# A change to a kernel

A Trainium2 kernel in raw Bass. Each change is traced through the code before it is run; then its result is given, and at the end why.

## The inputs

From the reference program:

~~~python
kernel_name = 'mk_xattn_ffn_d1_seqx_r4_be12e7'
~~~

The reference program's inputs, by name, type and shape:

~~~text
x: float32 [128, 128, 256]
ctx_768: float32 [128, 128, 192]
mask_BxS2_bf1: bool [128, 128]
L0_xattn_Wq: float32 [256, 256]
L0_xattn_Wk: float32 [192, 256]
L0_xattn_Wv: float32 [192, 256]
L0_xattn_Wo: float32 [256, 256]
L0_ffn_Wg: float32 [256, 16]
L0_ffn_bg: float32 [16]
L0_ffn_W1: float32 [16, 256, 1024]
L0_ffn_b1: float32 [16, 1024]
L0_ffn_W2: float32 [16, 1024, 256]
L0_ffn_b2: float32 [16, 256]
~~~

## The kernel

This version passes the check below. Parts that the changes do not touch are left out, as marked.

~~~python
from contextlib import ExitStack
import concourse.bass as bass
from concourse import mybir
F32 = mybir.dt.float32
F32R = mybir.dt.float32r
BF16 = mybir.dt.bfloat16
I32 = mybir.dt.int32
U8 = mybir.dt.uint8
ALU = mybir.AluOpType
ACT = mybir.ActivationFunctionType
AX_X = mybir.AxisListType.X
P = 128
B, S, D = 128, 128, 256
C = 192
CK = C // 2
H, HD = 16, 16
E, HID, CAP = 16, 1024, 1024
G = 4
NG = B // G
T = G * S
NT = B * S
DC = D // P
# ... lines 23 to 28 left out
VW = HD + 1
ROW = D + 4
MC = HID // P
NH = 2 * E
HS = CAP // 2
class Step:
    def __init__(self, c, j=None):
        self.c, self.j = c, j
    def has(self, d, n=NG):
        return self.j is not None or 0 <= self.c + d < n
    def n(self, per, d, k=0):
        const = per * (self.c + d) + k
        return const if self.j is None else self.j * (2 * per) + const
    def half(self, per, d, k=0):
        const = per * ((self.c + d) // 2) + k
        return const if self.j is None else self.j * per + const
    def par(self, d):
        return (self.c + d) % 2
def wait_apart(eng, sem, value):
    eng.wait_ge(sem, value)
    if not isinstance(value, int):
        eng.nop(nofuse=True)
def matmul_split(nc, out, a, b, first, last):
    nc.tensor.matmul(out, a[0], b[0], start=first, stop=False)
    nc.tensor.matmul(out, a[1], b[0], start=False, stop=False)
    return nc.tensor.matmul(out, a[0], b[1], start=False, stop=last)
class Chain:
    def __init__(self, eng, sem, per_loop=0):
        self.eng, self.sem, self.n, self.per_loop, self.j = eng, sem, 0, per_loop, None
    def mark(self, ins):
        ins.then_inc(self.sem, 1)
        self.n += 1
        return self.n
    def wait(self, n, apart=False):
        value = n if self.j is None else self.j * self.per_loop + n
        if apart:
            wait_apart(self.eng, self.sem, value)
        else:
            self.eng.wait_ge(self.sem, value)
    def link(self, ins, apart=False):
        self.wait(self.mark(ins), apart)
# ... lines 70 to 74 left out
def steps(eng, do, chain=None, first=-3, loop=(1, 13), last=NG):
# ... lines 76 to 87 left out
def attention_phase(nc, io, dr, sem):
    with ExitStack() as ctx:
        def sb(name, shape, dt=F32):
            return ctx.enter_context(nc.sbuf_tensor(name, shape, dt))
        def ps(name, shape, dt=F32):
            return ctx.enter_context(nc.psum_tensor(name, shape, dt))
        ident = sb("ident", [P, P])
        before = sb("before", [P, P], BF16)
        ones = sb("ones", [P, P], BF16)
        onesf = sb("onesf", [P, P])
# ... lines 98 to 107 stand in the diff
        exp_scale = sb("exp_scale", [P, B])
        group_scale = [sb(f"group_scale{i}", [P, G]) for i in range(2)]
        empty_row = sb("empty_row", [P, ROW])
# ... lines 111 to 118 stand in the diff
        Ks = [sb(f"Ks{i}", [P, H, T], BF16) for i in range(2)]
        V = [sb(f"V{i}", [P, G, H * VW + 16]) for i in range(2)]
        M = sb("M", [P, G, H])
        Mparts = sb("Mparts", [H, 2, T], BF16)
# ... lines 123 to 129 stand in the diff
        x2T = sb("x2T", [P, DC, T])
        st1 = sb("st1", [P, G, 6])
        ag1 = sb("ag1", [P, G, 2])
# ... lines 133 to 137 left out
        lg = sb("lg", [P, G, E])
        lmax = sb("lmax", [P, G])
        hit = sb("hit", [P, G, E])
        best = sb("best", [P, G])
# ... lines 142 to 153 left out
        psA = [ps(f"psA{i}", [P, T]) for i in range(2)]
        psS1 = [ps(f"psS1{i}", [P, G, S]) for i in range(2)]
        psS2 = [ps(f"psS2{i}", [P, G, S]) for i in range(2)]
        psAV = ps("psAV", [P, G, S])
        psO = ps("psO", [P, T])
        def flat(bank):
            return bank[:].rearrange("p g s -> p (g s)")
# ... lines 161 to 167 stand in the diff
        out_sb = io["out"].rearrange("b s d -> s b d")
        weights_loaded = sem("weights_loaded")
# ... lines 170 to 175 left out
        dve_const = sem("dve_const")
# ... lines 177 to 187 left out
        mT_done, v_done, xT_done, cT_done, qk_done, x2T_done, lg_done, pos_done = (
# ... lines 189 to 200 stand in the diff
        low_ready, rstd1_ready, rstd2_ready = (sem(x) for x in ("low_ready", "rstd1_ready", "rstd2_ready"))
        block = ctx.enter_context(nc.Block())
        @block.sync
# ... lines 204 to 213 stand in the diff
            wait_apart(sp, empty_ready, 1)
            rows = dr["rows"].rearrange("(p r) n -> p r n", p=P)
            sp.dma_start(rows, empty_row[:].rearrange("p (r n) -> p r n", r=1).broadcast_to([P, NT // P, ROW])).then_inc(rows_emptied, 16)
# ... lines 217 to 271 left out
        def _(pool):
# ... lines 273 to 287 left out
            def step(st):
# ... lines 289 to 295 left out
                if st.has(2):
                    for i in range(2 * DC):
                        wait_apart(pool, middle_kept, st.n(2 * DC, 2, i + 1))
                        part, c = parts[i // DC], i % DC
# ... lines 300 to 316 left out
        @block.scalar
# ... lines 318 to 324 stand in the diff
                    act.wait_ge(parts_stored[st.par(1)], st.half(64, 1, 64))
                nc.scalar.copy(parts[i // DC][:, i % DC, 0, :], qk_bank[i]).then_inc(high_kept, 1)
# ... lines 327 to 367 stand in the diff
                        if c == 0 and st.has(-2):
                            act.wait_ge(lg_done, st.n(1, -1))
# ... lines 370 to 376 stand in the diff
                            act.wait_ge(s2_done, st.n(16, 0, 4 * t + k + 1))
                            if k == 0 and (t >= 2 or st.has(-1)):
                                act.wait_ge(av_done, st.n(G, 0, t - 1))
                            if t == 0 and k == 0:
                                act.wait_ge(scale_ready, st.n(1, 0, 1))
                            nc.scalar.activation(
                                PT[t % 2][:, 4 * k:4 * k + 4, :], psS2[k % 2][:], ACT.Exp,
# ... lines 384 to 390 stand in the diff
                            on_turned_back(st, 0, t - 2)
                    if t >= 1 and st.has(0):
                        act.wait_ge(av_done, st.n(G, 0, t))
                        nc.scalar.copy(OT[:], psAV[:]).then_inc(ot_kept, 1)
            steps(act, step)
        @block.vector
        def _(dve):
# ... lines 398 to 409 left out
            chain.link(nc.vector.tensor_copy(PT[0][:, 0, :], mask8))
            nc.vector.tensor_scalar(maskrow[:], PT[0][:, 0, :], 1.0, BIG, ALU.subtract, ALU.mult).then_inc(maskrow_ready, 1)
            chain.link(nc.vector.tensor_reduce(anyrow[:], PT[0][:, 0, :], AX_X, ALU.max))
# ... lines 413 to 423 stand in the diff
            nc.vector.tensor_copy(exp_scale[:], psS2[0][:, 0, :]).then_inc(any_spread, 1)
            dve.wait_ge(any_spread, 2)
            def invert(st, d, b):
                dve.wait_ge(o_turned, st.n(G, d, b + 1))
                return chain.mark(nc.vector.reciprocal(inv[:], psO[:].rearrange("p (h w) -> p h w", w=32)[:, :, HD]))
            def norm(st, d, b, inverted):
                chain.wait(inverted)
                nc.vector.tensor_tensor(On[:], psO[:].rearrange("p (h w) -> p h w", w=32)[:, :, 0:HD],
                                        inv[:].rearrange("p (h w) -> p h w", w=1).broadcast_to([P, H, HD]),
                                        ALU.mult).then_inc(norm_done, 1)
            def add_residual(st, d, b):
                p = st.par(d)
# ... lines 436 to 442 stand in the diff
            def maxima(st, t, k):
                if st.has(1) and t < G:
                    dve.wait_ge(s1_done, st.n(16, 1, 4 * t + k + 1))
                    if t == 0 and k == 0 and st.has(0):
                        dve.wait_ge(mT_done, st.n(1, 1))
                    nc.vector.tensor_reduce(M[:, t, 4 * k:4 * k + 4], psS1[k % 2][:], AX_X, ALU.max).then_inc(max_done, 1)
            def leave_rest(st, i):
                dve.wait_ge(high_kept, st.n(4, 2, i + 1))
                if i >= 2 or st.has(1):
# ... lines 452 to 457 stand in the diff
                return a[:].rearrange("p (g e) -> p g e", e=1).broadcast_to([P, G, E])
            def step(st):
                p1, p3 = st.par(-1), st.par(3)
                route = st.has(-1)
                if st.has(0):
                    if st.has(-2):
                        wait_apart(dve, exp_done, st.n(16, -1))
                    nc.vector.tensor_copy(group_scale[st.par(0)][:], exp_scale[:, bass.ds(st.n(G, 0), G)]).then_inc(scale_ready, 1)
# ... lines 466 to 485 stand in the diff
                        dve.wait_ge(x2T_done, st.n(2, -1))
                    for b in range(G):
# ... lines 488 to 594 stand in the diff
                        dve.wait_ge(xT_done, st.n(2, 3))
                    for b in range(G):
                        last = normalise(xn[:, b, :], x_in[p3][:, b, :], ag1[:, b, 0:1], rstd1[:, b:b + 1])
# ... lines 598 to 607 left out
        def _(pe):
            pe.wait_ge(any_ready, 1)
            nc.tensor.matmul(psS2[0][:, 0, :], onesf[:], PT[0][:, 1, :], start=True, stop=True).then_inc(any_spread, 1)
            pe.wait_ge(dve_const, 1)
# ... lines 612 to 644 stand in the diff
                    last = nc.tensor.transpose(bank[0:cols, b * P:(b + 1) * P], src[:, b, at:at + cols], ident[:])
                last.then_inc(done, 1)
# ... lines 647 to 652 stand in the diff
                        last = nc.tensor.transpose(psA[0][0:H, b * P:(b + 1) * P], M[:, b, :], ident[:])
                    last.then_inc(mT_done, 1)
                if st.has(-1):
                    turn_on(st, -1, G - 2)
                if st.has(1):
# ... lines 658 to 709 stand in the diff
# ... lines 710 to 720 left out
            def scores_by_key(st, t, k):
                if not st.has(0) or t == G:
                    return
                if t == 0 and k == 0:
                    pe.wait_ge(mrows_loaded[st.par(0)], st.half(32, 0, 32))
                if t == 0 and k < 2 and st.has(2):
                    pe.wait_ge(rest_ready, st.n(4, 2, 1 + 2 * k))
                elif t or k >= 2 or st.has(-1):
                    pe.wait_ge(exp_done, st.n(16, 0, 4 * t + k - 1))
                p, r = st.par(0), KROWS + 3
                for i in range(4):
                    h = 4 * k + i
                    last = nc.tensor.matmul(psS2[k % 2][:, i, :], Ks[p][0:r, h, t * S:(t + 1) * S],
                                            Qs[p][0:r, h, t * S:(t + 1) * S], start=True, stop=True)
                last.then_inc(s2_done, 1)
            def scores_by_query(st, t, k):
                if not st.has(1) or t == G:
# ... lines 738 to 747 stand in the diff
                    pe.wait_ge(max_done, st.n(16, 1, 4 * t + k - 1))
                p, r = st.par(1), KROWS + 1
                for i in range(4):
                    h = 4 * k + i
                    last = nc.tensor.matmul(psS1[k % 2][:, i, :], Qs[p][0:r, h, t * S:(t + 1) * S],
                                            Ks[p][0:r, h, t * S:(t + 1) * S], start=True, stop=True)
                last.then_inc(s1_done, 1)
            def weigh_values(st, t, k):
# ... lines 756 to 760 left out
                if k == 0 and (t >= 2 or st.has(-1)):
                    pe.wait_ge(ot_kept, st.n(G, 0, t - 1))
# ... lines 763 to 766 left out
                if k == 3:
# ... lines 768 to 778 stand in the diff
                        positions(st)
                    scores_by_key(st, t, 1)
# ... lines 781 to 784 left out
                    if result and t < G:
                        turn_on(st, 0, t - 2)
                    scores_by_query(st, t, 2)
# ... lines 788 to 795 stand in the diff
        def sb(name, shape, dt=F32):
            return ctx.enter_context(nc.sbuf_tensor(name, shape, dt))
        def ps(name, shape, dt=F32):
            return ctx.enter_context(nc.psum_tensor(name, shape, dt))
        NS = HS // P
        ident = sb("ident2", [P, P])
# ... lines 802 to 806 left out
        w1 = [[sb(f"w1_{n}{i}", [P, DC, HID], F32R) for n in ("high", "low")] for i in range(2)]
        w2 = [[sb(f"w2_{n}{i}", [P, MC, D], F32R) for n in ("high", "low")] for i in range(2)]
        b2 = [sb(f"b2_{i}", [P, D]) for i in range(2)]
        rows = [sb(f"rows{i}", [P, NS, ROW]) for i in range(2)]
        ids = [sb(f"ids{i}", [P, NS], I32) for i in range(2)]
        xe = sb("xe", [P, NS, D])
        xeT = [[sb(f"xeT_{n}{i}", [P, DC, HS], F32R) for n in ("high", "low")] for i in range(2)]
        hf = [sb(f"hf{i}", [P, HS]) for i in range(2)]
        h = [sb(f"h_{n}", [P, MC, HS], F32R) for n in ("high", "low")]
# ... lines 816 to 822 left out
        rows_loaded = [sem(f"rows_loaded{i}") for i in range(2)]
# ... lines 824 to 828 left out
        xe_ready, xeT_done, xeT_high_ready, xeT_ready, h_done, hf_kept, h_high_ready, h_ready = (
            sem(x) for x in ("xe_ready", "xeT_done", "xeT_high_ready", "xeT_ready", "h_done", "hf_kept",
                             "h_high_ready", "h_ready"))
# ... lines 832 to 834 left out
        class Half(Step):
            def n(self, per, d, k=0):
                const = per * (self.c + d) + k
                return const if self.j is None else self.j * (4 * per) + const
            def half(self, per, d, k=0):
                const = per * ((self.c + d) // 2) + k
                return const if self.j is None else self.j * (2 * per) + const
# ... lines 842 to 858 left out
        def _(sp):
# ... lines 860 to 882 left out
            for p in range(2):
                wait_apart(sp, scattered[p], 16 * NS * NH // 2)
        @block.gpsimd
        def _(pool):
            nc.gpsimd.memset(ident[:], 0.0).then_inc(ident_zero, 1)
            wait_apart(pool, ident_zero, 1)
# ... lines 889 to 903 stand in the diff
                    for s in range(NS):
# ... lines 905 to 950 left out
        def _(dve):
# ... lines 952 to 954 left out
            def low(part, whole, high):
                return nc.vector.tensor_tensor(part, whole, high.bitcast(F32), ALU.subtract)
# ... lines 957 to 968 left out
            def low_of_xe(st, d):
                p = st.par(d)
                for c in range(DC):
                    dve.wait_ge(xeT_high_ready, st.n(2, d, c + 1))
                    low(xeT[p][1][:, c, :], psT[c][:], xeT[p][0][:, c, :]).then_inc(xeT_ready, 1)
            for i in range(4):
                low_of_weights(Half(0), 0, i)
            def do(st):
                if st.has(1, NH):
                    p = st.par(1)
# ... lines 979 to 988 stand in the diff
                    p = st.par(0)
                    if st.has(-2, NH):
                        dve.wait_ge(scattered[p], st.half(16 * NS, 0))
# ... lines 992 to 1041 left out
def build(nc, io):
    dr = {
        "rows": nc.dram_tensor("rows_dram", [NT, ROW], F32, kind="Internal").ap(),
        "qparts": nc.dram_tensor("qparts_dram", [2, 3, D, T], BF16, kind="Internal").ap(),
        "kparts": nc.dram_tensor("kparts_dram", [2, 3, D, T], BF16, kind="Internal").ap(),
        "maskrow": nc.dram_tensor("maskrow_dram", [B, S], BF16, kind="Internal").ap(),
    }
    with ExitStack() as ctx:
        def sem(name):
            return ctx.enter_context(nc.semaphore(name))
# ... lines 1052 to 1059 left out
    arrays, io = {}, {}
# ... lines 1061 to 1065 left out
        io[name] = nc.dram_tensor(f"in_{name}", a.shape, _mybir.dt.from_np(a.dtype), kind="ExternalInput").ap()
    io["out"] = nc.dram_tensor("out_dram", (B, S, D), F32, kind="ExternalOutput").ap()
    build(nc, io)
    result = _run(nc, [arrays], core_ids=[0])
    return result.results[0]["out_dram"]
~~~

## The check

Each version is built for the chip and then run in the instruction-level simulator with its race detector on. The run must end, and the outputs must be finite and agree with the reference within bounds. A version can fail by a data race, a semaphore race, a deadlock, NaN or inf, wrong values, a read of memory that it has not written, or a refusal by the build. The simulator fills memory that was never written with NaN and refuses most reads of bytes that still belong to an earlier tile.

## Change 1, to the kernel above

~~~diff
--- before.py
+++ after.py
@@ -98,10 +98,10 @@
         half_neg = sb("half_neg", [P, G])
         first_e = sb("first_e", [P, E])
         gate_bias = sb("gate_bias", [P, E])
-        wq = sb("wq", [P, DC, D])
-        wk = sb("wk", [CK, 2, D])
-        wv = sb("wv", [CK, 2, D])
-        wo = sb("wo", [P, DC, D])
+        wq = [sb(f"wq_{n}", [P, DC, D], F32R) for n in ("high", "low")]
+        wk = [sb(f"wk_{n}", [CK, 2, D], F32R) for n in ("high", "low")]
+        wv = [sb(f"wv_{n}", [CK, 2, D], F32R) for n in ("high", "low")]
+        wo = [sb(f"wo_{n}", [P, DC, D], F32R) for n in ("high", "low")]
         wg = sb("wg", [P, DC, P])
         maskrow = sb("maskrow", [B, S], BF16)
         anyrow = sb("anyrow", [B, 1])
@@ -111,8 +111,8 @@
         x_in = [sb(f"x_in{i}", [P, G, D]) for i in range(2)]
         c_in = [sb(f"c_in{i}", [P, G, C]) for i in range(2)]
         xn = sb("xn", [P, G, D])
-        xT = sb("xT", [P, DC, T])
-        cT = [sb(f"cT{i}", [CK, 2, T]) for i in range(2)]
+        xT = [sb(f"xT_{n}", [P, DC, T], F32R) for n in ("high", "low")]
+        cT = [[sb(f"cT_{n}{i}", [CK, 2, T], F32R) for n in ("high", "low")] for i in range(2)]
         parts = [sb(f"parts{i}", [P, DC, 3, T], BF16) for i in range(2)]
         rest = [sb(f"rest{i}", [P, T]) for i in range(2)]
         Qs = [sb(f"Qs{i}", [P, H, T], BF16) for i in range(2)]
@@ -123,7 +123,7 @@
         PT = [sb(f"PT{i}", [P, H, S]) for i in range(2)]
         OT = sb("OT", [P, G, S])
         On = sb("On", [P, H, HD])
-        OnT = sb("OnT", [P, DC, S])
+        OnT = [sb(f"OnT_{n}", [P, DC, S], F32R) for n in ("high", "low")]
         inv = sb("inv", [P, H])
         xr = [sb(f"xr{i}", [P, G, ROW]) for i in range(2)]
         xn2 = sb("xn2", [P, G, D])
@@ -161,7 +161,8 @@
         v_bank = (psA[1][:], flat(psS1[0]))
         xT_bank = (flat(psS1[1]), flat(psS2[0]))
         cT_bank = (flat(psS2[1]), psA[0][:])
-        x2T_bank = (psA[1][:], flat(psS1[0]))
+        x2T_bank = (psA[1][:], psO[:])
+        result_bank = (psA[0], psA[0], psO, psO)
         qk_bank = (flat(psS2[0]), flat(psS1[1]), flat(psS2[1]), psA[0][:])
         x2d = io["x"].rearrange("b s d -> s b d")
         c2d = io["ctx_768"].rearrange("b s d -> s b d")
@@ -189,12 +190,13 @@
             sem(x) for x in ("mT_done", "v_done", "xT_done", "cT_done", "qk_done", "x2T_done", "lg_done", "pos_done"))
         s1_done, s2_done, av_done, o_turned, on_turned, wo_done = (
             sem(x) for x in ("s1_done", "s2_done", "av_done", "o_turned", "on_turned", "wo_done"))
-        v_kept, xT_kept, cT_kept, high_kept, middle_kept, x2T_kept, exp_done, ot_kept, onT_kept, expl_done = (
-            sem(x) for x in ("v_kept", "xT_kept", "cT_kept", "high_kept", "middle_kept", "x2T_kept", "exp_done", "ot_kept",
-                             "onT_kept", "expl_done"))
+        v_kept, high_kept, middle_kept, x2T_kept, exp_done, ot_kept, expl_done = (
+            sem(x) for x in ("v_kept", "high_kept", "middle_kept", "x2T_kept", "exp_done", "ot_kept", "expl_done"))
+        xT_high_kept, cT_high_kept, onT_high_kept = (sem(x) for x in ("xT_high_kept", "cT_high_kept", "onT_high_kept"))
         xn_ready, xn2_ready, stats1, rest_ready, max_done, mparts_ready, norm_done, x1_done, stats2, lg_kept, oh_ready, route_ready, pos_kept = (
             sem(x) for x in ("xn_ready", "xn2_ready", "stats1", "rest_ready", "max_done", "mparts_ready", "norm_done", "x1_done", "stats2",
                              "lg_kept", "oh_ready", "route_ready", "pos_kept"))
+        xT_ready, cT_ready, onT_ready = (sem(x) for x in ("xT_ready", "cT_ready", "onT_ready"))
         scale_ready = sem("scale_ready")
         dve_chain = sem("dve_chain")
         pool_chain = sem("pool_chain")
@@ -204,10 +206,9 @@
         def _(sp):
             sp.dma_start(x_in[0][:], x2d[:, 0:G, :]).then_inc(x_loaded[0], 16)
             sp.dma_start(c_in[0][:], c2d[:, 0:G, :]).then_inc(c_loaded[0], 16)
-            sp.dma_start(xT[:, :, 0:D], io["L0_xattn_Wq"].rearrange("(c p) n -> p c n", p=P)).then_inc(weights_loaded, 16)
-            sp.dma_start(cT[0][:, :, 0:D], io["L0_xattn_Wk"].rearrange("(c p) n -> p c n", p=CK)).then_inc(weights_loaded, 16)
-            sp.dma_start(wv[:], io["L0_xattn_Wv"].rearrange("(c p) n -> p c n", p=CK)).then_inc(weights_loaded, 16)
-            sp.dma_start(wo[:], io["L0_xattn_Wo"].rearrange("(c p) n -> p c n", p=P)).then_inc(weights_loaded, 16)
+            for staged, name, rows in ((xn[:, 0:2, :], "L0_xattn_Wq", P), (xn2[0:CK, 0:2, :], "L0_xattn_Wk", CK),
+                                       (xn[0:CK, 2:4, :], "L0_xattn_Wv", CK), (xn2[:, 2:4, :], "L0_xattn_Wo", P)):
+                sp.dma_start(staged, io[name].rearrange("(c p) n -> p c n", p=rows)).then_inc(weights_loaded, 16)
             sp.dma_start(gate_bias[:], io["L0_ffn_bg"].rearrange("(a n) -> a n", a=1).broadcast_to([P, E])).then_inc(weights_loaded, 16)
             sp.dma_start(lg[:, 0:DC, :], io["L0_ffn_Wg"].rearrange("(c p) n -> p c n", p=P)).then_inc(weights_loaded, 16)
             sp.dma_start(M[:, :, :].rearrange("p g h -> p (g h)").bitcast(U8)[:, 0:S], io["mask_BxS2_bf1"]).then_inc(mask_loaded, 16)
@@ -318,7 +319,7 @@
         def _(act):
             def on_turned_back(st, d, b):
                 act.wait_ge(on_turned, st.n(G, d, b + 1))
-                nc.scalar.copy(OnT[:].rearrange("p c s -> p (c s)"), psO[:, 0:D]).then_inc(onT_kept, 1)
+                nc.scalar.copy(OnT[0][:].rearrange("p c s -> p (c s)"), result_bank[b][:, 0:D]).then_inc(onT_high_kept, 1)
             def high(st, i):
                 act.wait_ge(qk_done, st.n(4, 2, i + 1))
                 if i == 0 and st.has(1):
@@ -327,41 +328,45 @@
             def middle(st, i):
                 act.wait_ge(rest_ready, st.n(4, 2, i + 1))
                 nc.scalar.copy(parts[i // DC][:, i % DC, 1, :], rest[i % 2][:]).then_inc(middle_kept, 1)
+            def keep_values(st, i):
+                act.wait_ge(v_done, st.n(2, 1, i + 1))
+                if i == 0 and st.has(-1):
+                    act.wait_ge(av_done, st.n(G, 0))
+                if i == 0:
+                    act.wait_ge(dve_const, 1)
+                dst = V[st.par(1)][:, 2 * i:2 * i + 2, 0:H * VW].rearrange("p b (h w) -> p b h w", w=VW)
+                for b in range(2):
+                    last = nc.scalar.copy(dst[:, b, :, 0:HD], v_bank[i][:, b * D:(b + 1) * D].rearrange("p (h w) -> p h w", w=HD))
+                last.then_inc(v_kept, 1)
+            def high_of_x(st, c):
+                act.wait_ge(xT_done, st.n(2, 2, c + 1))
+                if c == 0 and st.has(1):
+                    act.wait_ge(qk_done, st.n(4, 2))
+                nc.scalar.copy(xT[0][:, c, :], xT_bank[c]).then_inc(xT_high_kept, 1)
+            def high_of_c(st, c):
+                act.wait_ge(cT_done, st.n(2, 2, c + 1))
+                nc.scalar.copy(cT[st.par(2)][0][:, c, :], cT_bank[c][0:CK, :]).then_inc(cT_high_kept, 1)
             def step(st):
                 if st.has(-1):
                     on_turned_back(st, -1, G - 2)
                 if st.has(1):
-                    p = st.par(1)
-                    for i in range(2):
-                        act.wait_ge(v_done, st.n(2, 1, i + 1))
-                        if i == 0 and st.has(-1):
-                            act.wait_ge(av_done, st.n(G, 0))
-                        if i == 0:
-                            act.wait_ge(dve_const, 1)
-                        dst = V[p][:, 2 * i:2 * i + 2, 0:H * VW].rearrange("p b (h w) -> p b h w", w=VW)
-                        for b in range(2):
-                            last = nc.scalar.copy(dst[:, b, :, 0:HD], v_bank[i][:, b * D:(b + 1) * D].rearrange("p (h w) -> p h w", w=HD))
-                        last.then_inc(v_kept, 1)
-                if st.has(2):
-                    for c in range(DC):
-                        act.wait_ge(xT_done, st.n(2, 2, c + 1))
-                        if c == 0:
-                            act.wait_ge(dve_const, 1)
-                            if st.has(1):
-                                act.wait_ge(qk_done, st.n(4, 2))
-                        nc.scalar.copy(xT[:, c, :], xT_bank[c]).then_inc(xT_kept, 1)
+                    keep_values(st, 0)
+                if st.has(2):
+                    high_of_x(st, 0)
+                    high_of_x(st, 1)
+                    high_of_c(st, 0)
+                if st.has(1):
+                    keep_values(st, 1)
                 if st.has(-1):
                     on_turned_back(st, -1, G - 1)
                 if st.has(2):
-                    p = st.par(2)
-                    for c in range(2):
-                        act.wait_ge(cT_done, st.n(2, 2, c + 1))
-                        nc.scalar.copy(cT[p][:, c, :], cT_bank[c][0:CK, :]).then_inc(cT_kept, 1)
+                    high_of_c(st, 1)
                     high(st, 0)
                     high(st, 1)
                     middle(st, 0)
                     high(st, 2)
                     middle(st, 1)
+                    high(st, 3)
                 if st.has(-1):
                     for c in range(DC):
                         act.wait_ge(x2T_done, st.n(2, -1, c + 1))
@@ -370,7 +375,6 @@
                         nc.scalar.copy(x2T[:, c, :], x2T_bank[c]).then_inc(x2T_kept, 1)
                 if st.has(2):
                     middle(st, 2)
-                    high(st, 3)
                 for t in range(G + 1):
                     for k in range(4):
                         if st.has(0) and t < G:
@@ -384,7 +388,7 @@
                                 scale=group_scale[st.par(0)][:, t:t + 1]).then_inc(exp_done, 1)
                         if t == 0 and k == 0 and st.has(2):
                             middle(st, 3)
-                        if t == 1 and k == 1 and st.has(-1):
+                        if t == 2 and k == 1 and st.has(-1):
                             act.wait_ge(oh_ready, st.n(1, 0))
                             nc.scalar.activation(expl[:], lg[:], ACT.Exp).then_inc(expl_done, 1)
                         if k == 2 and 2 <= t < G and st.has(0):
@@ -413,11 +417,20 @@
             dve.wait_ge(pool_const2, 2)
             nc.vector.tensor_scalar(PT[0][:, 1, :], ident[:], anyrow[:, 0:1], SCALE, ALU.mult, ALU.mult).then_inc(any_ready, 1)
             dve.wait_ge(weights_loaded, 96)
-            for c in range(DC):
-                nc.vector.tensor_copy(wq[:, c, :].rearrange("p (d h) -> p d h", h=H),
-                                      xT[:, c, 0:D].rearrange("p (h d) -> p d h", d=HD))
-                nc.vector.tensor_copy(wk[:, c, :].rearrange("p (d h) -> p d h", h=H),
-                                      cT[0][:, c, 0:D].rearrange("p (h d) -> p d h", d=HD))
+            weights = ((wq, xn[:, 0:2, :], True), (wk, xn2[0:CK, 0:2, :], True), (wv, xn[0:CK, 2:4, :], False),
+                       (wo, xn2[:, 2:4, :], False))
+            def ordered(w, permute):
+                return w.rearrange("p (h d) -> p d h", d=HD) if permute else w
+            def blocks(w, permute):
+                return w.rearrange("p (d h) -> p d h", h=H) if permute else w
+            for w, staged, permute in weights:
+                for c in range(2):
+                    last = nc.vector.tensor_copy(blocks(w[0][:, c, :], permute), ordered(staged[:, c, :], permute))
+            chain.link(last)
+            for w, staged, permute in weights:
+                for c in range(2):
+                    nc.vector.tensor_tensor(blocks(w[1][:, c, :], permute), ordered(staged[:, c, :], permute),
+                                            blocks(w[0][:, c, :].bitcast(F32), permute), ALU.subtract)
             chain.link(nc.vector.tensor_copy(wg[:, :, 0:E], lg[:, 0:DC, :]))
             dve.sem_inc(dve_const, 1)
             dve.wait_ge(any_spread, 1)
@@ -436,7 +449,7 @@
                 dve.wait_ge(wo_done, st.n(G, d, b + 1))
                 if b == 0:
                     dve.wait_ge(xr_loaded[p], st.half(16, d, 16))
-                nc.vector.tensor_tensor(xr[p][:, b, 0:D], psO[:, 0:D], xr[p][:, b, 0:D], ALU.add).then_inc(x1_done, 1)
+                nc.vector.tensor_tensor(xr[p][:, b, 0:D], result_bank[b][:, D:2 * D], xr[p][:, b, 0:D], ALU.add).then_inc(x1_done, 1)
             def stats_of_x1(st, d, b):
                 dve.wait_ge(x1_done, st.n(G, d, b + 1))
                 return chain.mark(nc.vector.bn_stats(st2[:, b, :], xr[st.par(d)][:, b, 0:D]))
@@ -452,6 +465,19 @@
                     dve.wait_ge(low_ready, st.n(4, 2, i - 1))
                 nc.vector.tensor_tensor(rest[i % 2][:], qk_bank[i], parts[i // DC][:, i % DC, 0, :],
                                         ALU.subtract).then_inc(rest_ready, 1)
+            def low(part, whole, high):
+                return nc.vector.tensor_tensor(part, whole, high.bitcast(F32), ALU.subtract)
+            def low_of_x(st, c):
+                dve.wait_ge(xT_high_kept, st.n(2, 2, c + 1))
+                low(xT[1][:, c, :], xT_bank[c], xT[0][:, c, :]).then_inc(xT_ready, 1)
+            def low_of_c(st, c):
+                dve.wait_ge(cT_high_kept, st.n(2, 2, c + 1))
+                a = cT[st.par(2)]
+                low(a[1][:, c, :], cT_bank[c][0:CK, :], a[0][:, c, :]).then_inc(cT_ready, 1)
+            def low_of_on(st, d, b):
+                dve.wait_ge(onT_high_kept, st.n(G, d, b + 1))
+                low(OnT[1][:].rearrange("p c s -> p (c s)"), result_bank[b][:, 0:D],
+                    OnT[0][:].rearrange("p c s -> p (c s)")).then_inc(onT_ready, 1)
             def normalise(out, x, mean, rstd):
                 return nc.vector.tensor_scalar(out, x, mean, rstd, ALU.subtract, ALU.mult)
             def spread(a):
@@ -466,20 +492,36 @@
                     dve.wait_ge(mT_done, st.n(1, 0, 1))
                     if st.has(-1):
                         dve.wait_ge(mrows_loaded[st.par(-1)], st.half(32, -1, 32))
-                    chain.link(nc.vector.tensor_scalar(Mparts[:, 0, :], psA[0][0:H, :], -1.0, None, ALU.mult))
+                    n = chain.mark(nc.vector.tensor_scalar(Mparts[:, 0, :], psA[0][0:H, :], -1.0, None, ALU.mult))
+                if st.has(-1):
+                    low_of_on(st, -1, G - 2)
+                if st.has(0):
+                    chain.wait(n)
                     nc.vector.scalar_tensor_tensor(out=Mparts[:, 1, :], in0=psA[0][0:H, :], scalar=-1.0,
                                                    in1=Mparts[:, 0, :], op0=ALU.mult, op1=ALU.subtract).then_inc(mparts_ready, 1)
+                if st.has(2):
+                    low_of_x(st, 0)
                 if st.has(-1):
                     add_residual(st, -1, G - 2)
+                if st.has(2):
+                    low_of_x(st, 1)
+                    low_of_c(st, 0)
+                if st.has(-1):
+                    n = invert(st, -1, G - 1)
                     stats_of_x1(st, -1, G - 2)
-                    norm(st, -1, G - 1, invert(st, -1, G - 1))
+                    norm(st, -1, G - 1, n)
+                    low_of_on(st, -1, G - 1)
+                if st.has(2):
+                    low_of_c(st, 1)
+                    leave_rest(st, 0)
+                if st.has(-1):
                     add_residual(st, -1, G - 1)
                     chain.wait(stats_of_x1(st, -1, G - 1), apart=True)
                     for b in range(G):
                         last = nc.vector.bn_aggr(ag2[:, b, :], st2[:, b, :])
                     last.then_inc(stats2, 1)
                 if st.has(2):
-                    leave_rest(st, 0)
+                    leave_rest(st, 1)
                 if st.has(-1):
                     dve.wait_ge(rstd2_ready, st.n(1, 0))
                     if st.has(-2):
@@ -488,107 +530,110 @@
                         last = normalise(xn2[:, b, :], xr[p1][:, b, 0:D], xr[p1][:, b, D + 2:D + 3], xr[p1][:, b, D + 3:D + 4])
                     last.then_inc(xn2_ready, 1)
                 if st.has(2):
-                    leave_rest(st, 1)
                     leave_rest(st, 2)
                     leave_rest(st, 3)
-                if route:
-                    dve.wait_ge(lg_done, st.n(1, 0))
-                    nc.vector.tensor_tensor(lg[:], psA[1][:].rearrange("p (g e) -> p g e", e=P)[:, :, 0:E],
-                                            gate_bias[:].rearrange("p (g e) -> p g e", g=1).broadcast_to([P, G, E]),
-                                            ALU.add).then_inc(lg_kept, 1)
-                maxima(st, 0, 0)
-                if route:
-                    dve.wait_ge(lg_kept, st.n(1, 0))
-                    n = chain.mark(nc.vector.tensor_reduce(lmax[:], lg[:], AX_X, ALU.max))
-                maxima(st, 0, 1)
-                if route:
-                    chain.wait(n)
-                    n = chain.mark(nc.vector.tensor_tensor(hit[:], lg[:], spread(lmax), ALU.is_equal))
-                maxima(st, 0, 2)
-                if route:
-                    chain.wait(n)
-                    n = chain.mark(nc.vector.tensor_tensor(
-                        hit[:], hit[:], first_e[:].rearrange("p (g e) -> p g e", g=1).broadcast_to([P, G, E]), ALU.mult))
-                maxima(st, 0, 3)
-                if route:
-                    chain.wait(n)
-                    n = chain.mark(nc.vector.tensor_reduce(best[:], hit[:], AX_X, ALU.max))
                 def stats_of_x(t):
                     if st.has(3):
                         if t == 0:
                             dve.wait_ge(x_loaded[p3], st.half(16, 3, 16))
                         return chain.mark(nc.vector.bn_stats(st1[:, t, :], x_in[p3][:, t, :]))
+                maxima(st, 0, 0)
+                maxima(st, 0, 1)
+                if route:
+                    dve.wait_ge(lg_done, st.n(1, 0))
+                    nc.vector.tensor_tensor(lg[:], psA[1][:].rearrange("p (g e) -> p g e", e=P)[:, :, 0:E],
+                                            gate_bias[:].rearrange("p (g e) -> p g e", g=1).broadcast_to([P, G, E]),
+                                            ALU.add).then_inc(lg_kept, 1)
+                maxima(st, 0, 2)
+                if route:
+                    dve.wait_ge(lg_kept, st.n(1, 0))
+                    n = chain.mark(nc.vector.tensor_reduce(lmax[:], lg[:], AX_X, ALU.max))
+                maxima(st, 0, 3)
+                if route:
+                    chain.wait(n)
+                    n = chain.mark(nc.vector.tensor_tensor(hit[:], lg[:], spread(lmax), ALU.is_equal))
                 stats_of_x(0)
                 maxima(st, 1, 0)
+                if route:
+                    chain.wait(n)
+                    n = chain.mark(nc.vector.tensor_tensor(
+                        hit[:], hit[:], first_e[:].rearrange("p (g e) -> p g e", g=1).broadcast_to([P, G, E]), ALU.mult))
+                maxima(st, 1, 1)
+                if route:
+                    chain.wait(n)
+                    n = chain.mark(nc.vector.tensor_reduce(best[:], hit[:], AX_X, ALU.max))
+                maxima(st, 1, 2)
                 if route:
                     chain.wait(n)
                     n = chain.mark(nc.vector.tensor_tensor(onehot[:], hit[:], spread(best), ALU.is_equal))
                     nc.vector.tensor_tensor(lg[:], lg[:], spread(lmax), ALU.subtract).then_inc(oh_ready, 1)
-                maxima(st, 1, 1)
+                stats_of_x(1)
+                maxima(st, 1, 3)
                 if route:
                     chain.wait(n)
                     n = chain.mark(nc.vector.tensor_reduce(count[:], onehot[:].rearrange("p g e -> p e g"), AX_X, ALU.add))
-                maxima(st, 1, 2)
+                maxima(st, 2, 0)
+                if st.has(0):
+                    m = invert(st, 0, 0)
+                stats_of_x(2)
+                if st.has(0):
+                    norm(st, 0, 0, m)
+                maxima(st, 2, 1)
                 if route:
                     chain.wait(n)
                     counted = chain.mark(nc.vector.tensor_tensor(seenf[:], seenf[:], count[:], ALU.add))
-                maxima(st, 1, 3)
-                stats_of_x(1)
-                maxima(st, 2, 0)
-                if st.has(0):
-                    n = invert(st, 0, 0)
-                stats_of_x(2)
-                if st.has(0):
-                    norm(st, 0, 0, n)
-                maxima(st, 2, 1)
+                maxima(st, 2, 2)
+                if st.has(0):
+                    low_of_on(st, 0, 0)
+                maxima(st, 2, 3)
                 if route:
                     dve.wait_ge(pos_done, st.n(1, 0))
                     nc.vector.tensor_tensor(posx[:], psA[1][:, 0:G * E].rearrange("p (g e) -> p g e", e=E), onehot[:],
                                             ALU.mult).then_inc(pos_kept, 1)
                     chain.wait(counted)
                     nc.vector.tensor_copy(seen[:], seenf[:])
-                maxima(st, 2, 2)
+                maxima(st, 3, 0)
+                if st.has(0):
+                    m = invert(st, 0, 1)
+                all_stats = stats_of_x(3)
+                if st.has(0):
+                    norm(st, 0, 1, m)
+                    add_residual(st, 0, 0)
+                maxima(st, 3, 1)
                 if route:
                     dve.wait_ge(pos_kept, st.n(1, 0))
                     n = chain.mark(nc.vector.tensor_reduce(pos[:], posx[:], AX_X, ALU.add))
                     m = chain.mark(nc.vector.tensor_scalar(slotf[:], best[:], -float(CAP), float(CAP * E), ALU.mult, ALU.add))
-                maxima(st, 2, 3)
+                if st.has(3):
+                    chain.wait(all_stats, apart=True)
+                    for b in range(G):
+                        last = nc.vector.bn_aggr(ag1[:, b, :], st1[:, b, :])
+                    last.then_inc(stats1, 1)
+                if st.has(0):
+                    stats_of_x1(st, 0, 0)
+                maxima(st, 3, 2)
                 if route:
                     chain.wait(m)
                     nc.vector.tensor_scalar(over[:], pos[:], float(CAP), NOWHERE, ALU.is_ge, ALU.mult)
                     n = chain.mark(nc.vector.tensor_tensor(slotf[:], slotf[:], pos[:], ALU.add))
                 if st.has(0):
-                    add_residual(st, 0, 0)
-                maxima(st, 3, 0)
-                if st.has(0):
-                    m = invert(st, 0, 1)
-                all_stats = stats_of_x(3)
-                if st.has(0):
-                    norm(st, 0, 1, m)
-                maxima(st, 3, 1)
-                if st.has(3):
-                    if st.j is None or st.has(3):
-                        chain.wait(all_stats, apart=True)
-                    for b in range(G):
-                        last = nc.vector.bn_aggr(ag1[:, b, :], st1[:, b, :])
-                    last.then_inc(stats1, 1)
-                if st.has(0):
-                    stats_of_x1(st, 0, 0)
+                    low_of_on(st, 0, 1)
+                maxima(st, 3, 3)
                 if route:
                     chain.wait(n)
                     nc.vector.tensor_tensor(sloti[p1][:], slotf[:], over[:], ALU.add)
                     dve.wait_ge(expl_done, st.n(1, 0))
                     n = chain.mark(nc.vector.tensor_reduce(esum[:], expl[:], AX_X, ALU.add))
-                maxima(st, 3, 2)
+                if st.has(0):
+                    m = invert(st, 0, 2)
                 if route:
                     chain.wait(n)
                     nc.vector.reciprocal(xr[p1][:, :, D], esum[:])
                     nc.vector.tensor_copy(xr[p1][:, :, D + 1], token[:])
                     nc.vector.tensor_scalar(token[:], token[:], float(T), None, ALU.add).then_inc(route_ready, 1)
-                maxima(st, 3, 3)
-                if st.has(0):
+                if st.has(0):
+                    norm(st, 0, 2, m)
                     add_residual(st, 0, 1)
-                    norm(st, 0, 2, invert(st, 0, 2))
                 if st.has(3):
                     dve.wait_ge(rstd1_ready, st.n(1, 4))
                     if st.has(2):
@@ -612,33 +657,42 @@
             pe.wait_ge(any_spread, 2)
             def turn_o(st, d, b):
                 pe.wait_ge(ot_kept, st.n(G, d, b + 1))
-                if b >= 1 or st.has(d - 1):
+                if b == G - 1:
                     pe.wait_ge(x1_done, st.n(G, d, b))
+                elif b >= 1:
+                    pe.wait_ge(norm_done, st.n(G, d, b))
                 for g in range(4):
                     last = nc.tensor.transpose(psO[:, g * P:(g + 1) * P], OT[:, g, :], ident[:])
                 last.then_inc(o_turned, 1)
             def turn_on(st, d, b):
                 pe.wait_ge(norm_done, st.n(G, d, b + 1))
+                if b == 0 and st.has(2):
+                    pe.wait_ge(rest_ready, st.n(4, 2, 4))
                 for c in range(DC):
-                    last = nc.tensor.transpose(psO[:, c * P:(c + 1) * P], On[:, c * 8:(c + 1) * 8, :].rearrange("p h w -> p (h w)"), ident[:])
+                    last = nc.tensor.transpose(result_bank[b][:, c * P:(c + 1) * P],
+                                               On[:, c * 8:(c + 1) * 8, :].rearrange("p h w -> p (h w)"), ident[:])
                 last.then_inc(on_turned, 1)
             def project(st, d, b):
-                pe.wait_ge(onT_kept, st.n(G, d, b + 1))
+                pe.wait_ge(onT_ready, st.n(G, d, b + 1))
+                if b == 1:
+                    pe.wait_ge(x1_done, st.n(G, d, b))
                 for c in range(DC):
-                    last = nc.tensor.matmul(psO[:, 0:D], OnT[:, c, :], wo[:, c, :], start=(c == 0), stop=(c == DC - 1))
+                    last = matmul_split(nc, result_bank[b][:, D:2 * D], [a[:, c, :] for a in OnT],
+                                        [w[:, c, :] for w in wo], c == 0, c == DC - 1)
                 last.then_inc(wo_done, 1)
             def queries_keys(st, i):
                 w, a = ((wq, xT), (wk, cT[st.par(2)]))[i // DC]
                 m = (i % DC) * P
                 for c in range(2):
-                    last = nc.tensor.matmul(qk_bank[i], w[:, c, m:m + P], a[:, c, :], start=(c == 0), stop=(c == 1))
+                    last = matmul_split(nc, qk_bank[i], [part[:, c, m:m + P] for part in w],
+                                        [part[:, c, :] for part in a], c == 0, c == 1)
                 last.then_inc(qk_done, 1)
             def values(st, i):
                 for b in range(2):
                     for c in range(2):
                         at = (2 * i + b) * S
-                        last = nc.tensor.matmul(v_bank[i][:, b * D:(b + 1) * D], cT[st.par(1)][:, c, at:at + S], wv[:, c, :],
-                                                start=(c == 0), stop=(c == 1))
+                        last = matmul_split(nc, v_bank[i][:, b * D:(b + 1) * D], [a[:, c, at:at + S] for a in cT[st.par(1)]],
+                                            [w[:, c, :] for w in wv], c == 0, c == 1)
                 last.then_inc(v_done, 1)
             def turn(bank, src, cols, at, done):
                 for b in range(G):
@@ -647,6 +701,8 @@
             def between_scores(st):
                 if st.has(1):
                     pe.wait_ge(rest_ready, st.n(4, 2))
+                if st.has(-1):
+                    pe.wait_ge(x1_done, st.n(G, -1, 2))
                 if st.has(0):
                     pe.wait_ge(max_done, st.n(16, 1))
                     for b in range(G):
@@ -658,52 +714,52 @@
                     if st.has(-2):
                         pe.wait_ge(pos_kept, st.n(1, -1))
                     values(st, 0)
-                if st.has(-1):
-                    project(st, -1, G - 2)
-                if st.has(1):
-                    values(st, 1)
-                if st.has(-1):
-                    turn_o(st, -1, G - 1)
                 if st.has(2):
                     pe.wait_ge(xn_ready, st.n(1, 2, 1))
                     turn(xT_bank[0], xn, P, 0, xT_done)
+                if st.has(-1):
+                    project(st, -1, G - 2)
+                if st.has(2):
+                    p = st.par(2)
                     if st.has(-1):
                         pe.wait_ge(exp_done, st.n(16, 0))
                     turn(xT_bank[1], xn, P, P, xT_done)
-                if st.has(-1):
-                    turn_on(st, -1, G - 1)
-                if st.has(2):
-                    p = st.par(2)
                     pe.wait_ge(c_loaded[p], st.half(16, 2, 16))
                     turn(cT_bank[0], c_in[p], CK, 0, cT_done)
+                if st.has(-1):
+                    turn_o(st, -1, G - 1)
+                if st.has(1):
+                    values(st, 1)
+                if st.has(-1):
+                    turn_on(st, -1, G - 1)
+                if st.has(2):
                     if st.has(0):
                         pe.wait_ge(mparts_ready, st.n(1, 0, 1))
                     turn(cT_bank[1], c_in[p], CK, CK, cT_done)
+                    pe.wait_ge(xT_ready, st.n(2, 2, 2))
+                    queries_keys(st, 0)
                 if st.has(-1):
                     project(st, -1, G - 1)
                 if st.has(2):
-                    pe.wait_ge(xT_kept, st.n(2, 2, 2))
-                    queries_keys(st, 0)
                     queries_keys(st, 1)
-                    pe.wait_ge(cT_kept, st.n(2, 2, 2))
+                    pe.wait_ge(cT_ready, st.n(2, 2, 2))
                     queries_keys(st, 2)
+                    queries_keys(st, 3)
                 if st.has(-1):
                     pe.wait_ge(xn2_ready, st.n(1, 0))
                     if st.has(1):
-                        pe.wait_ge(v_kept, st.n(2, 1, 2))
+                        pe.wait_ge(v_kept, st.n(2, 1, 1))
                     elif st.has(-2):
                         pe.wait_ge(pos_kept, st.n(1, -1))
                     turn(x2T_bank[0], xn2, P, 0, x2T_done)
                     turn(x2T_bank[1], xn2, P, P, x2T_done)
-                if st.has(2):
-                    queries_keys(st, 3)
-                if st.has(-1):
-                    pe.wait_ge(x2T_kept, st.n(2, 0))
-                    for b in range(G):
-                        for c in range(DC):
-                            last = nc.tensor.matmul(psA[1][:, b * P:(b + 1) * P], x2T[:, c, b * P:(b + 1) * P], wg[:, c, :],
-                                                    start=(c == 0), stop=(c == DC - 1))
-                    last.then_inc(lg_done, 1)
+            def gate_scores(st):
+                pe.wait_ge(x2T_kept, st.n(2, 0))
+                for b in range(G):
+                    for c in range(DC):
+                        last = nc.tensor.matmul(psA[1][:, b * P:(b + 1) * P], x2T[:, c, b * P:(b + 1) * P], wg[:, c, :],
+                                                start=(c == 0), stop=(c == DC - 1))
+                last.then_inc(lg_done, 1)
             def positions(st):
                 pe.wait_ge(oh_ready, st.n(1, 0))
                 if st.has(-2):
@@ -738,10 +794,7 @@
                     return
                 if t == 0 and k == 0:
                     pe.wait_ge(stack_loaded[st.par(1)], st.half(160, 1, 160))
-                    if st.has(-1):
-                        pe.wait_ge(x2T_kept, st.n(2, 0))
-                    else:
-                        pe.wait_ge(v_kept, st.n(2, 1, 2))
+                    pe.wait_ge(v_kept, st.n(2, 1, 2))
                 elif t == 0 and k == 1 and st.has(2):
                     pe.wait_ge(rest_ready, st.n(4, 2, 2))
                 elif t or k >= 2:
@@ -768,11 +821,18 @@
                     last.then_inc(av_done, 1)
             def step(st):
                 between_scores(st)
-                for t in range(G + 1):
+                for k in range(4):
+                    if k == 2 and st.has(-1):
+                        gate_scores(st)
+                    scores_by_key(st, 0, k)
+                    scores_by_query(st, 0, k)
+                for t in range(1, G + 1):
                     result = st.has(0) and t >= 2
                     scores_by_key(st, t, 0)
                     scores_by_query(st, t, 0)
                     weigh_values(st, t, 0)
+                    if result and t >= 3:
+                        project(st, 0, t - 3)
                     if result:
                         turn_o(st, 0, t - 2)
                     if t == 2 and st.has(-1):
@@ -788,8 +848,6 @@
                     scores_by_key(st, t, 3)
                     weigh_values(st, t, 3)
                     scores_by_query(st, t, 3)
-                    if result and t < G:
-                        project(st, 0, t - 2)
             steps(pe, step)
 def expert_phase(nc, io, dr, sem):
     with ExitStack() as ctx:
@@ -889,15 +947,6 @@
             nc.gpsimd.affine_select(out=ident[:], in_=ident[:], compare_op=ALU.not_equal, fill=1.0, base=0,
                                     pattern=[[-1, P]], channel_multiplier=1).then_inc(ident_ready, 1)
             def do(st):
-                if st.has(1, NH):
-                    p = st.par(1)
-                    wait_apart(pool, rows_loaded[p], st.half(16, 1, 16))
-                    if st.has(0, NH):
-                        wait_apart(pool, xeT_done, st.n(2, 1))
-                    for s in range(NS):
-                        last = nc.gpsimd.tensor_scalar(xe[:, s, :], rows[p][:, s, 0:D], rows[p][:, s, D + 2:D + 3],
-                                                       rows[p][:, s, D + 3:D + 4], ALU.subtract, ALU.mult)
-                    last.then_inc(xe_ready, 1)
                 if st.has(0, NH):
                     p = st.par(0)
                     wait_apart(pool, out_ready, st.n(1, 0, 1))
@@ -979,10 +1028,20 @@
                     if st.has(-1, NH):
                         wait_apart(dve, h_high_ready, st.n(MC, 0))
                     nc.vector.tensor_copy(bias[p][:], b1T[:, bass.ds(st.expert(MC, 1), MC)]).then_inc(bias_ready, 1)
-                if st.has(0, NH):
-                    for m in range(MC):
+                for m in range(MC):
+                    if st.has(0, NH):
                         dve.wait_ge(h_high_ready, st.n(MC, 0, m + 1))
                         low(h[1][:, m, :], hf[m % 2][:], h[0][:, m, :]).then_inc(h_ready, 1)
+                    if st.has(1, NH) and m >= MC - NS:
+                        s = m - (MC - NS)
+                        if s == 0:
+                            dve.wait_ge(rows_loaded[p], st.half(16, 1, 16))
+                            if st.has(0, NH):
+                                dve.wait_ge(xeT_done, st.n(2, 1))
+                        last = nc.vector.tensor_scalar(xe[:, s, :], rows[p][:, s, 0:D], rows[p][:, s, D + 2:D + 3],
+                                                       rows[p][:, s, D + 3:D + 4], ALU.subtract, ALU.mult)
+                        if s == NS - 1:
+                            last.then_inc(xe_ready, 1)
                 if st.has(1, NH):
                     low_of_xe(st, 1)
                 if st.has(0, NH):
~~~

### Trace

1. Hunks in order.
- Tiles: wq, wk, wv, wo, xT, cT, OnT become F32R high/low pairs.
- Banks: x2T_bank[1] moves from psS1[0] to psO. New result_bank = (psA[0], psA[0], psO, psO).
- Semaphores: *_kept splits into *_high_kept (ACT) and *_ready (DVE).
- SP: the weights are staged in xn and xn2.
- ACT: high copies, reordered step, expl moved to t == 2.
- DVE: weight split, low_of_x/c/on, reordered routing.
- PE: new waits in turn_o, turn_on and project; matmul_split; gate_scores moved into t = 0; project moved earlier.
- Expert phase: the xe normalisation moves from Pool to DVE.

2. SBUF growth per partition: wq, wk, wv and wo +2048 B each = 8192; xT +4096; cT 2×4096 = 8192; OnT +1024. The sum is 21504 B.
Printed tiles before the change: Qs, Ks 65536; PT 16384; parts 12288; V 9216; x_in 8192; c_in 6144; xn, xn2, xT, x2T 16384; cT 8192; rest 4096; xr 8320; weights 9216; OT, On, OnT 4096; Mparts 2048; small tiles about 5000. That is about 175 KB, and 196.6 KB after the change. The Trainium skill, "SBUF — State Buffer", gives about 208 KiB (212992 B) usable. The omitted tiles look like routing scalars, so the margin is roughly 16 KB.

3. Weight staging. DVE reads xn and xn2 after `weights_loaded, 96`; 4+2 DMAs × 16 = 96 still holds. The low pass follows `chain.link(last)`. The `wg` copy is linked after it, before `dve_const`, which PE awaits. Later writers of xn and xn2 are DVE normalise instructions, behind that link. Slices xn[:,0:2] and xn[0:CK,2:4] are disjoint. Every staged byte read was loaded.

4. Chain count per loop. New marks: Mparts goes from `link` to `mark` plus `wait` (one mark as before). invert and stats_of_x1 keep their numbers, and the routing marks are only moved. `chain.wait(n)` after Mparts runs only under has(0), where n was set. The value that per_loop gets for this chain is not printed.

5. psA[0] through step c:
- M transposes: after `x1_done, n(G,-1,2)`, which covers add_residual(b=1) of the previous group reading result_bank[1]. low_of_on(1) precedes it through onT_ready → project → wo_done.
- Mparts reads, then cT_bank[1] after `mparts_ready`.
- queries_keys(3) writes qk_bank[3] after `cT_ready, n(2,2,2)`, when both readers are done.
- turn_on(b=0) waits `rest_ready, n(4,2,4)`. Without has(2) but with has(0) (c = 30, 31) the last reader is Mparts. turn_on waits norm_done, which DVE posts later in its own order than mparts_ready; no explicit wait on that semaphore is printed.
- turn_on(b=1) at t=3 follows project(0) on PE. DVE's add_residual(0) reads psA[0][:, D:2D] while turn_on(1) writes [:, 0:D]: could these collide? turn_on(1) waits norm_done for b=1. DVE order is `norm(st, 0, 1, m)` then `add_residual(st, 0, 0)`. So norm_done(1) fires and releases both PE's transposes into psA[0] and DVE's read of psA[0].

6. Following that suspicion with c = 0.
- PE at t=3: project(0,0) posts wo_done = 1; turn_o(1) waits ot_kept ≥ 2 and norm_done ≥ 1; o_turned = 2.
- DVE: invert(1), stats, norm(1) posts norm_done = 2. add_residual(0) waits only wo_done ≥ 1 and xr_loaded, then reads psA[0] columns 256–511.
- PE: `if result and t < G: turn_on(st, 0, t - 2)` gives b=1. It waits `norm_done` ≥ 2; the rest_ready wait applies only to b == 0. It then writes psA[0] columns 0–255.
- The x1_done wait for b == 1 stands in project, which comes at t=4, too late. turn_o waits x1_done only for b == G−1.
- PE instructions between turn_o and turn_on: scores_by_key(3,1) waits exp_done; the unprinted lines 781–784 presumably hold score and weigh calls. scores_by_query(3,1) waits max_done n(16,1,12), which is maxima(2,3), posted before add_residual(0). The printed order puts scores_by_query(3,2) after turn_on, and it waits n(16,1,13), maxima(3,0), also earlier.
Nothing printed orders the read against the write. psA[0] is [P, 512] fp32, exactly one bank, all four quadrants. The Trainium skill, "PSUM — Partial Sum Buffer", states that two engines on one bank × quadrant collide even on disjoint columns. The bytes differ; the bank does not.

7. psO. b=2 at t=4: turn_o(2) waits norm_done for b=1, the last reader. Next step: turn_on(2) after its norm, ACT high, DVE low, project(2) after onT_ready, add_residual(2), turn_o(3) after `x1_done` n(G,-1,3), turn_on(3), project(3). The x2T transposes wait xn2_ready, which follows stats2 and add_residual(3). turn_o(0) of the next group has no wait of its own on `x1_done` or `norm_done`, yet gate_scores waited `x2T_kept, n(2,0)` earlier on PE. At c=0 psO has no earlier user. These accesses are ordered.

8. OnT reuse. ACT writes OnT[0] for b after on_turned, and PE issued project(b−1) before turn_on(b) in every case: project(0) at t=3 before turn_on(1); project(1) at t=4 before turn_on(2); project(2) before turn_on(3). The matmuls complete in program order, so on_turned covers the earlier reads.

9. Other banks in between_scores.
- xT_bank[1] = psS2[0] and cT_bank[0] = psS2[1] are written after exp_done n(16,0).
- queries_keys(0,1) come after xT_ready 2, and (2) after cT_ready 2.
- values(1) writes psS1[0], whose maxima are covered by max_done n(16,1). scores_by_query(0,0) waits v_kept 2.
- x2T_bank[0] = psA[1] waits v_kept 1 under has(1), for the copy of values(0).
- gate_scores and positions share psA[1]; positions waits oh_ready, which follows lg_kept.

10. Deadlock check, start of a step.
- PE turn_on(2) → ACT → DVE low_of_on(2) → project(2), placed after values(0) and the first x transpose.
- ACT high_of_c(0) needs cT_done 1, issued after project(2). DVE low_of_x(0) comes after low_of_on(2), so no cycle forms.
- DVE norm(3) needs turn_o(3), which needs add_residual(2), earlier on DVE.
- DVE low_of_c(1) needs the cT[1] transpose, after turn_on(3).
- leave_rest(0) needs qk 1; project(3) needs low_of_on(3), already done.
- gate_scores at k=2 needs x2T_kept; ACT posts it before the exps. DVE's lg wait follows maxima(0,1), whose scores precede gate_scores.
- positions at t=2 needs oh_ready, posted after maxima(1,2). ACT's expl at t=2, k=1 has the same need.
No cycle appears.

11. Expert phase. xe is written by DVE after `rows_loaded` and `xeT_done`; xe_ready is posted once per half at s = 3 (m = 7), the same count as before. `p` is set under has(1). PE's wait on xe_ready and its position relative to h_ready are not printed.

12. Weighing. Space and the F32R operands appear buildable, so the build should go through. The fault found is the unordered pair in psA[0]: add_residual(0) reading against turn_on(1) writing, both released by norm(1), from step c = 0 onward. It lacks an ordering edge on every schedule. It escapes only if the detector tracks bytes rather than banks, or if lines 781–784 carry a later wait. The forecast is a PSUM bank conflict.

Verdict before the run: it fails with a data race (chance of passing: 30 in 100).

### Result

The version failed with a data race.

~~~text
PsumBankConflict: PSUM bank conflict (core 0): PE WRITE(psA0) and the earlier DVE READ(psA0) both use PSUM bank 0, partitions 0-31, and nothing orders them: the earlier instruction is DVE instruction #135 and engine PE is only synchronized with DVE instructions through #134.
Prior Instruction I-1909 : DVE TensorTensor wait:S[xr_loaded0]>=16 out=[dt.float32@xr0_set:[[1040, 128], [1, 256]]] in=[dt.float32@psA0_set+256:[[512, 128], [1, 256]], dt.float32@xr0_set:[[1040, 128], [1, 256]]] op=AluOpType.add  update:S[x1_done]++1
Current Instruction I-3768 :  PE Matmult wait:S[norm_done]>=2 out=[dt.float32@psA0_set:[[512, 128], [1, 128]]] in=[dt.float32@ident_set:[[128, 128], [1, 128]], dt.float32@On_set:[[256, 128], [1, 128]]] start_tensor_calc=True stop_tensor_calc=True is_transpose=True tile_size=(128, 128) tile_position=(0, 0) 
~~~

## Trying a fix

Step 6 found this pair: DVE I-1909 is `add_residual` for b = 0, PE I-3768 is `turn_on` for b = 1, released by `norm_done` >= 2. The `x1_done` wait placed in `project` comes too late. It has to stand in `turn_on`, before the transposes into psA[0].

~~~diff
--- before.py
+++ after.py
@@ -669,4 +669,6 @@
                 if b == 0 and st.has(2):
                     pe.wait_ge(rest_ready, st.n(4, 2, 4))
+                if b == 1:
+                    pe.wait_ge(x1_done, st.n(G, d, b))
                 for c in range(DC):
                     last = nc.tensor.transpose(result_bank[b][:, c * P:(c + 1) * P],
@@ -675,6 +677,4 @@
             def project(st, d, b):
                 pe.wait_ge(onT_ready, st.n(G, d, b + 1))
-                if b == 1:
-                    pe.wait_ge(x1_done, st.n(G, d, b))
                 for c in range(DC):
                     last = matmul_split(nc, result_bank[b][:, D:2 * D], [a[:, c, :] for a in OnT],
~~~

The wait on `x1_done` orders the b = 0 read before the b = 1 transposes, and PE order then covers project(1). It should not deadlock: project(0) is already issued, and DVE reaches add_residual(0) without needing a score that PE issues after `turn_on`. No count or space changes. The other printed uses of psA[0] and psO have ordering edges. The main risk is a second fault hidden behind this one, perhaps in the expert phase or the left-out lines. Chance of passing: 77 in 100.

The patched version passed the check.

The run confirms that one wait on `x1_done`, moved ahead of the transposes, suffices for the simulator; the patched version was not run on a chip. It cures the fault with the order that the shared bank needs. PE gives up the overlap of the b = 1 transposes, and of the instructions queued behind them, with that add. The rest of the change stays, and the printed code shows no other place to mend.

## Why change 1 failed

The rule is in the message and in the Trainium skill, "PSUM — Partial Sum Buffer": two engines on one bank × quadrant at once collide even on disjoint columns. In the original kernel `turn_o` waited on `x1_done` for every b ≥ 1 and came before `turn_on` on PE; the change kept that wait only for `b == G - 1`. On a chip an overlap would raise `PSUM_COLLISION` and could corrupt the residual add (not run).

The trace in hindsight. Step 6 decided it, from the suspicion raised in step 5. Steps 5 and 12 are loose where the norm releases the DVE read as well: that read follows the norm in DVE order and waits for `wo_done`, as step 6 has it. One item of step 1 is false: `project` moved later, not earlier (for b = 0 from the end of t = 2 into t = 3, for b = 1 from the end of t = 3 into t = 4); step 6 used the right order. Step 4 holds for the number of marks, but not for their values: among others, `invert` for b = 3 and `stats_of_x1` for b = 2 of the previous group exchange their chain numbers, which is harmless because each wait uses the value that its mark returned. The first result settles both doubts of step 12: the detector tracks banks, and the unprinted lines before `turn_on` carry no wait that covers the read. The version built, so the tiles fit and the F32R operands were accepted. Step 2 guessed at omitted tiles and step 6 at the unprinted PE calls; steps 4 and 11 left `per_loop` and the `xe_ready` wait unchecked, and the patched version passes with both as they were. No second fault showed.

To carry over. When a raw Bass change places two results in different columns of one PSUM bank, in the same quadrants, list every PE write into them and check that, for each read by another engine, the wait on it stands before the first PE write that comes after it, whichever columns that write takes, and not only before a later write to the columns that were read.
